# A change to a kernel

A Trainium2 kernel in raw Bass. Each change is traced through the code before it is run; then its result is given, and at the end why.

## The inputs

From the reference program:

~~~python
kernel_name = 'mk_seq_postln_d1_jaxref_r8_f908d2'
_drawn_inputs = setup_inputs
def setup_inputs(seed: int=0):
    np.random.seed(seed)
    _w = jnp.asarray
    def _L0_attn_setup():
        import jax, jax.numpy as jnp
        import numpy as np
        B, S, H, N, D = (2, 256, 128, 16, 64)
        PAD = -30000.0
        key = jax.random.key(seed)
        kx, kqkv, kout, krpe = jax.random.split(key, 4)
        x = jax.random.normal(kx, (B, S, H), jnp.float32)
        qkv = jax.random.normal(kqkv, (H, 3, N, D), jnp.float32) * H ** (-0.5)
        out_w = jax.random.normal(kout, (N, D, H), jnp.float32) * (N * D) ** (-0.5)
        rpe_bias = jax.random.normal(krpe, (N, S), jnp.float32) * 0.02
        return {'x': x, 'qkv': qkv, 'out_w': out_w, 'rpe_bias': rpe_bias}
    _L0_attn_in = _L0_attn_setup()
    def _L0_ffn_setup():
        import jax, jax.numpy as jnp
        import numpy as np
        DIM = 128
        def _reference_tuple_inner(x, W_r, W_k, W_v, mu_r, mu_k):
            B, T, C = x.shape
            x_prev = jnp.concatenate([jnp.zeros((B, 1, C), x.dtype), x[:, :-1, :]], axis=1)
            xr = mu_r * x + (1.0 - mu_r) * x_prev
            xk = mu_k * x + (1.0 - mu_k) * x_prev
            r = jax.nn.sigmoid(jnp.einsum('btc,dc->btd', xr, W_r))
            k = jnp.einsum('btc,dc->btd', xk, W_k)
            k_act = jnp.square(jax.nn.relu(k))
            out = r * jnp.einsum('btc,dc->btd', k_act, W_v)
            new_state = x[:, -1, :]
            return (out, new_state)
        key = jax.random.key(seed)
        ks = jax.random.split(key, 6)
        B, T, C = (8, 256, DIM)
        x = jax.random.normal(ks[0], (B, T, C), dtype=jnp.float32)
        s = 1.0 / np.sqrt(C)
        W_r = jax.random.uniform(ks[1], (C, C), jnp.float32, -s, s)
        W_k = jax.random.uniform(ks[2], (C, C), jnp.float32, -s, s)
        W_v = jax.random.uniform(ks[3], (C, C), jnp.float32, -s, s)
        mu_r = jax.random.uniform(ks[4], (C,), jnp.float32)
        mu_k = jax.random.uniform(ks[5], (C,), jnp.float32)
        return {'x': x, 'W_r': W_r, 'W_k': W_k, 'W_v': W_v, 'mu_r': mu_r, 'mu_k': mu_k}
    _L0_ffn_in = _L0_ffn_setup()
    _d = {'L0_attn_x': _L0_attn_in['x'], 'L0_attn_qkv': _L0_attn_in['qkv'], 'L0_attn_out_w': _L0_attn_in['out_w'], 'L0_attn_rpe_bias': _L0_attn_in['rpe_bias'], 'L0_ffn_W_r': _L0_ffn_in['W_r'], 'L0_ffn_W_k': _L0_ffn_in['W_k'], 'L0_ffn_W_v': _L0_ffn_in['W_v'], 'L0_ffn_mu_r': _L0_ffn_in['mu_r'], 'L0_ffn_mu_k': _L0_ffn_in['mu_k']}
    _x0 = _d['L0_attn_x']
    _d['L0_attn_x'] = jax.random.normal(jax.random.fold_in(jax.random.key(seed), 1), (4, 1024, 128), dtype=_x0.dtype)
    del _x0
    return _d
def setup_inputs(seed=0):
    import zlib
    import numpy as np
    out = dict(_drawn_inputs(seed))
    spreads = {}
    factors = {'L0_attn_rpe_bias': 6.542, 'L0_ffn_W_r': 3.161, 'L0_ffn_mu_r': 6.247}
    for name, (base, spread) in spreads.items():
        noise = np.random.default_rng([zlib.crc32(name.encode()), seed]).standard_normal(out[name].shape)
        drawn = base * np.exp(spread * noise) if base else spread * noise
        out[name] = jnp.asarray(drawn.astype(out[name].dtype))
    for name, factor in factors.items():
        out[name] = (out[name] * factor).astype(out[name].dtype)
    return out
~~~

## The kernel

This version passes the check below. Parts that the changes do not touch are left out, as marked.

~~~python
import concourse.bass as bass
from concourse import mybir
from contextlib import ExitStack
F32 = mybir.dt.float32
F32R = mybir.dt.float32r
ALU = mybir.AluOpType
ACT = mybir.ActivationFunctionType
BATCH, SEQ, C = 4, 1024, 128
HEADS, D, SPAN = 16, 64, 256
P = 128
PAIRS = HEADS // 2
PAIR_STEPS = BATCH * PAIRS
TILES = SEQ // P
GROUP = 4
NEAR = SPAN + P
FAR = SEQ - NEAR
BANK = 512
SHORTEST = 256
MASKED = 30000.0
EPS = 1e-5
SCALE = -(D ** -0.5)
ROWS = [(h, i) for g in range(TILES // GROUP) for h in range(2) for i in range(GROUP * g, GROUP * g + GROUP)]
NROWS = len(ROWS)
LEAD = 4
PSLOTS = 8
def bank_list():
    out = []
    for r, (_, i) in enumerate(ROWS):
        for b0 in range(0, i + 1, 4):
            out.append((r, b0, min(4, i + 1 - b0)))
    return out
def score_at(r):
    if r < NROWS // 2:
        return BANK * (r % 4)
    width = P * (ROWS[r][1] + 1)
    return SEQ * (r % 2) + ((SEQ - width) // 2 if width - BANK < SHORTEST else 0)
def score_end(r):
    return score_at(r) + P * (ROWS[r][1] + 1 if ROWS[r][1] >= GROUP else GROUP)
def rows_since(r):
    return next(k for k in range(1, NROWS)
                if score_at((r - k) % NROWS) < score_end(r) and score_at(r) < score_end((r - k) % NROWS))
BANKS = bank_list()
NBANKS = len(BANKS)
EVACUATOR = "010110010100010101110111"
def evacuated(engine, k):
    return sum(int(c) == engine for c in EVACUATOR[:k + 1])
EVACUATED = [evacuated(engine, NBANKS) for engine in range(2)]
PROJ_SLOTS = (2, 3, 5, 7, 10, 15)
NPROJ = len(PROJ_SLOTS)
OUT_PROJ, LN1_RSTD, LN1 = 0, 1, 2
X1_T, SHIFT = 4, 4
X1_BANK = 4
LATE_SLOT = 8
RK_PROJ, GATE = 9, 11
V_PROJ, LN2_RSTD, LN2 = 12, 15, 15
TILE_MATMULS = (OUT_PROJ, RK_PROJ, V_PROJ)
WIDE = 4
MIX_FAR = (2, 5)
MIX_NEAR = 11
TILE_LAG = PAIRS + 1
CH = 13
INV_READY = (4, 13)
INV_BANK = (5, 21)
def build(nc, x, qkv, out_w, rpe, w_r, w_k, w_v, mu_r, mu_k, out):
    seq_d = nc.dram_tensor("bias_by_distance", (HEADS, 4 * P), F32, kind="Internal").ap()
    toeplitz = bass.AP(seq_d.tensor, 0, [[4 * P, HEADS], [1, P], [1, NEAR]])
    mix_d = nc.dram_tensor("mix_transposed", (PAIR_STEPS, P, SEQ), F32, kind="Internal").ap()
    inv_d = nc.dram_tensor("inverse_sums", (2, 2, 2 * GROUP, P), F32, kind="Internal").ap()
    xt_d = nc.dram_tensor("x_transposed", (BATCH, P, SEQ), F32, kind="Internal").ap()
    x_tiles = x.rearrange("b (t p) c -> p (b t) c", p=P)
    x_rows = x.rearrange("b s c -> (b s) c")
    out_rows = out.rearrange("b s c -> (b s) c")
    qkv_pairs = qkv.rearrange("c m (r h) d -> r c m (h d)", h=2)
    wo_pairs = out_w.rearrange("(r h) d c -> (h d) r c", h=2)
    with ExitStack() as ctx:
        def sb(name, shape, dt=F32):
            return ctx.enter_context(nc.sbuf_tensor(name, shape, dt))
        def ps(name, shape):
            return ctx.enter_context(nc.psum_tensor(name, shape, F32))
        def sem(name):
            return ctx.enter_context(nc.semaphore(name))
        ident = sb("ident", [P, P])
        wo = sb("wo", [P, PAIRS, C])
        w_t = sb("w_t", [P, 3, C])
        mu = sb("mu", [P, 4])
        eps = sb("eps", [P, 1])
        one = sb("one", [P, 1])
        x_cur = sb("x_cur", [P, SEQ])
        w_cur = [sb(f"w_cur{a}", [P, 3, P]) for a in range(2)]
        q_hi, q_lo, k_hi, k_lo = (sb(n, [P, SEQ], F32R) for n in ("q_hi", "q_lo", "k_hi", "k_lo"))
        v_pair = [sb(f"v_pair{a}", [P, TILES, P]) for a in range(2)]
        stacks = [sb(f"stacks{a}", [P, 6, SEQ], F32R) for a in range(2)]
        table = [sb(f"table{a}", [P, 2, SEQ]) for a in range(2)]
# ... lines 94 to 103 left out
        y1 = sb("y1", [P, C])
        o_tile = sb("o_tile", [P, C])
        x1 = sb("x1", [P, C])
        x1_t = sb("x1_t", [P, 1 + SEQ])
        shift = sb("shift", [P, 2, P])
        xr_t = sb("xr_t", [P, P])
        xk_t = sb("xk_t", [P, P])
        gate1, k_act, y2 = xr_t, xk_t, y1
        y3, gate = shift[:, 0, :], shift[:, 1, :]
        stats = sb("stats", [P, 2, 6])
        mv = sb("mv", [P, 2, 2])
        lnv = sb("lnv", [P, 2])
        rstd = sb("rstd", [P, 2])
        mix_last = [stacks[0][:, k, :].bitcast(F32) for k in range(6)] + [table[0][:, 0, :]]
        x_last = x_cur[:, :].rearrange("p (t c) -> p t c", c=C)
        y1_l, x1_l, shr_l, shk_l, xr_l, xk_l, gate_l, k_l = (prob[:, k, :] for k in range(8))
        y3_l, o_l = shr_l, shk_l
        stats_l = sb("stats_last", [P, 2, TILES, 6])
        mv_l = sb("mv_last", [P, 2, TILES, 2])
        lnv_l = sb("lnv_last", [P, 2, TILES])
        rstd_l = sb("rstd_last", [P, 2, TILES])
        x_t = [pt[1][1][:, 2 * b:2 * b + 2, :].rearrange("p a s -> p (a s)") for b in range(1, BATCH)]
        x_in = prob[:, 0:BATCH, :].rearrange("p a (t c) -> p (a t) c", c=C)
        rpe_in = pt[0][0][0:HEADS, 0, 0:SPAN]
        rpe_t = pt[0][0][:, 1, 0:2 * HEADS].rearrange("p (a n) -> p a n", a=2)
# ... lines 129 to 134 left out
        ps_o = ps("ps_o", [P, GROUP * P])
        ps_m = ps("ps_m", [P, 4 * P])
        s_in_x, s_in_w, s_in_rpe, s_in_mu = [sem("in_x_first"), sem("in_x_rest")], sem("in_w"), sem("in_rpe"), sem("in_mu")
        s_const = sem("const")
# ... lines 139 to 171 left out
        s_e1, s_e4, s_e6, s_e8 = sem("out_projected"), sem("x1_transposed"), sem("rk_projected"), sem("v_projected")
        s_chain = sem("tile_chain")
        s_ln = sem("log_var")
        s_rstd = sem("rstd_ready")
        s_x1t = sem("x1_t_ready")
        s_sig = sem("exp_gate")
        s_store = sem("stored")
        last = {k: sem(f"last_{k}") for k in (
            "x_loaded", "mix_loaded", "out_projected", "pair_projected", "part1", "y1", "stats1", "mv1", "ln1",
            "rstd1", "x1", "x1_transposed", "x1_t", "shifted", "xrk", "rk_projected", "relu_k", "k_squared", "gate", "log_gate",
            "v_projected", "y2", "y3", "stats2", "mv2", "ln2", "rstd2", "out", "stored")}
        def drive(step):
            for n in range(PAIR_STEPS):
                step(n, prev=n > 0, tile_too=n >= TILE_LAG, more=n + 1 < PAIR_STEPS)
        def proj_bank(m, c):
            if m == 0:
                return (ps_m[:, :], ps_o[:, :], ps_s[1][:, 0:512], ps_s[1][:, 512:])[c % 4]
            return ps_m[:, :]
        def chunk_of(m, c):
            return (c % 2, c // 2) if m == 0 else (c // 2, c % 2)
        def q_st(h, n):
            return stacks[n % 2][:, 3 * h, :]
        def k_st(h, n, low_part):
            return stacks[n % 2][:, 3 * h + 1 + low_part, :]
        def columns(w):
            return slice(WIDE * P * w, WIDE * P * (w + 1))
        def rows_ahead(n, more, slot):
            if slot + LEAD < NROWS:
                return [(n, slot + LEAD)]
            return [(n + 1, slot + LEAD - NROWS)] if more else []
        block = ctx.enter_context(nc.Block())
        @block.sync
        def _(sp):
            sp.dma_start(rpe_in, rpe).then_inc(s_in_rpe, 16)
            sp.dma_start(x_in[:, 0:TILES, :], x_tiles[:, 0:TILES, :]).then_inc(s_in_x[0], 16)
            sp.dma_start(w_cur[0][:, :, :], qkv_pairs[0, :, :, :]).then_inc(s_w[0], 16)
            sp.dma_start(x_in[:, TILES:, :], x_tiles[:, TILES:, :]).then_inc(s_in_x[1], 16)
            def stack_q(n, h, done, cols=slice(0, SEQ)):
                own, dst = slice(D * h, D * h + D), q_st(h, n)
                sp.dma_start(dst[0:D, cols].bitcast(F32), q_hi[own, cols].bitcast(F32)).then_inc(done, 16)
                sp.dma_start(dst[D:P, cols].bitcast(F32), q_lo[own, cols].bitcast(F32)).then_inc(done, 16)
            def stack_k(n, h, done, cols=slice(0, SEQ)):
                own = slice(D * h, D * h + D)
                for dst, part in ((k_st(h, n, 0), k_hi), (k_st(h, n, 1), k_lo)):
                    for rows in (slice(0, D), slice(D, P)):
                        sp.dma_start(dst[rows, cols].bitcast(F32), part[own, cols].bitcast(F32)).then_inc(done, 16)
            def load_table(n):
                for h in range(2):
                    sp.dma_start(table[n % 2][:, h, 0:NEAR], toeplitz[n % PAIRS * 2 + h, :, :])\
                        .then_inc(s_table[n % 2][h], 16)
# ... lines 222 to 234 left out
            stack_k(0, 0, s_stack[0], second)
            sp.wait_ge(s_xt, BATCH - 1)
            for b in range(1, BATCH):
                sp.dma_start(xt_d[b, :, :], x_t[b - 1]).then_inc(s_xt_dram, 16)
            def load_weights(m):
                sp.wait_ge(s_proj, NPROJ * (m - 1))
                sp.dma_start(w_cur[m % 2][:, :, :], qkv_pairs[m % PAIRS, :, :, :]).then_inc(s_w[m % 2], 16)
            def load_x_transposed(b):
                sp.wait_ge(s_proj, NPROJ * PAIRS * b)
                if b == 1:
                    sp.wait_ge(s_xt_dram, 16 * (BATCH - 1))
                sp.dma_start(x_cur[:, :], xt_d[b, :, :]).then_inc(s_x, 16)
            def store_mix(n, g):
                sp.wait_ge(s_o, 2 * n + g + 2)
                sp.dma_start(mix_d[n, :, GROUP * P * g:GROUP * P * (g + 1)], mix_sb[g][:, :]).then_inc(s_mix_d[g], 16)
            def store_inverse(n, g):
                sp.wait_ge(s_inv_t[g], n + 1)
                sp.dma_start(inv_d[n % 2, g, :, :], inv_t[g][:, :]).then_inc(s_inv_d[g], 16)
            def spread_inverse(n, g):
                sp.wait_ge(s_inv_d[g], 16 * n + 16)
                if n > 0:
                    sp.wait_ge(s_o, 2 * n + g)
                for h in range(2):
                    sums = inv_d[n % 2, g, GROUP * h:GROUP * h + GROUP, :].rearrange("(a i) q -> a (i q)", a=1)
                    sp.dma_start(inv_all[g][D * h:D * h + D, :], sums.broadcast_to([D, GROUP * P]))\
                        .then_inc(s_inv_all[g], 16)
            def tile_loads(e):
                sp.wait_ge(s_chain, CH * e + 1)
                sp.dma_start(x_res[:, :], x_rows[e * P:e * P + P, :]).then_inc(s_xres, 16)
                for g in range(2):
                    sp.wait_ge(s_mix_d[g], 16 * PAIRS * (e // TILES + 1) + 16)
                tiles = mix_d.rearrange("(b r) d (t s) -> b t d r s", r=PAIRS, s=P)
                sp.dma_start(mix_tile[:, :, :], tiles[e // TILES, e % TILES, :, :, :]).then_inc(s_mixt, 16)
            def tile_store(e):
                sp.wait_ge(s_chain, CH * e + 2 * CH)
                sp.dma_start(out_rows[e * P:e * P + P, :], o_tile[:, :]).then_inc(s_store, 16)
            def load_mix_last(first, end):
                for g in range(2):
                    sp.wait_ge(s_mix_d[g], 16 * (PAIR_STEPS - PAIRS + end) + 16)
                for k in range(first, end):
                    sp.dma_start(mix_last[k], mix_d[PAIR_STEPS - PAIRS + k, :, :]).then_inc(last["mix_loaded"], 16)
            def step(n, prev, tile_too, more):
                if more and n > 0:
                    sp.wait_ge(s_biased, NROWS * n + 2)
                if more:
                    load_table(n + 1)
                if n + 2 < PAIR_STEPS:
                    load_weights(n + 2)
                if prev:
# ... lines 284 to 290 left out
                else:
                    sp.wait_ge(s_x, 16 * BATCH)
                    sp.wait_ge(s_proj, NPROJ * PAIR_STEPS)
                    sp.dma_start(x_last, x_tiles[:, TILES * (BATCH - 1):, :]).then_inc(last["x_loaded"], 16)
                    sp.wait_ge(s_biased, NROWS * n + 2)
                    load_mix_last(0, PAIRS - 2)
# ... lines 297 to 303 left out
                        stack_k(n + 1, h, s_stack[h])
                if n + 1 >= TILE_LAG:
                    tile_loads(n + 1 - TILE_LAG)
                if not more:
                    load_mix_last(PAIRS - 2, PAIRS - 1)
                store_mix(n, 0) if more else None
                store_inverse(n, 1)
                if (n + 2) % PAIRS == 0 and n + 2 < PAIR_STEPS:
                    load_x_transposed((n + 2) // PAIRS)
                if tile_too:
                    tile_store(n - TILE_LAG)
            drive(step)
            spread_inverse(PAIR_STEPS - 1, 1)
            tile_store(PAIR_STEPS - TILE_LAG)
            for w in range(TILES // WIDE):
                sp.wait_ge(last["out"], w + 1)
                sp.dma_start(out.rearrange("b (t p) c -> b p t c", p=P)[BATCH - 1, :, WIDE * w:WIDE * (w + 1), :],
                             o_l[:, WIDE * P * w:WIDE * P * (w + 1)].rearrange("p (t c) -> p t c", c=C))\
                    .then_inc(last["stored"], 16)
            sp.wait_ge(last["stored"], 16 * TILES // WIDE)
            sp.wait_ge(s_store, 16 * (BATCH - 1) * TILES + 16)
        @block.gpsimd
        def _(pool):
            pool.memset(ident[:, :], 0.0).then_inc(s_const, 1)
            pool.wait_ge(s_const, 1)
            pool.affine_select(out=ident[:, :], in_=ident[:, :], compare_op=ALU.not_equal, fill=1.0, base=0,
                               pattern=[[-1, P]], channel_multiplier=1).then_inc(s_const, 1)
            pool.memset(above, 1.0).then_inc(s_const, 1)
            pool.wait_ge(s_const, 3)
            pool.affine_select(out=above, in_=above, compare_op=ALU.is_gt, fill=0.0, base=0,
                               pattern=[[P, 2], [-1, SPAN]], channel_multiplier=1).then_inc(s_const, 1)
            for a in range(2):
                pool.memset(table[a][:, :, NEAR:], 0.0).then_inc(s_zero, 1)
            pool.memset(x1_t[:, 0:1], 0.0).then_inc(s_zero, 1)
            pool.memset(eps[:, :], EPS).then_inc(s_zero, 1)
            pool.memset(one[:, :], 1.0).then_inc(s_zero, 1)
            for w in range(TILES // WIDE):
                cols = columns(w)
                pool.wait_ge(last["relu_k"], w + 1)
                nc.gpsimd.tensor_tensor(k_l[:, cols], k_l[:, cols], k_l[:, cols], ALU.mult)\
                    .then_inc(last["k_squared"], 1)
        @block.scalar
        def _(act):
            nc.scalar.preload_act_table_set("natural_log_exp_and_others")
            for a, w in enumerate((w_r, w_k, w_v)):
                act.dma_start(w_raw[:, a, :], w).then_inc(s_in_w, 16)
            act.dma_start(w_cur[1][:, :, :], qkv_pairs[1, :, :, :]).then_inc(s_w[1], 16)
            for a, m in enumerate((mu_r, mu_k)):
                act.dma_start(mu[:, a:a + 1], m.rearrange("(c a) -> c a", a=1)).then_inc(s_in_mu, 16)
            act.dma_start(wo[:, :, :], wo_pairs).then_inc(s_in_w, 16)
            def copy_x(b):
                act.wait_ge(s_setup_t, b + 2)
                nc.scalar.activation(x_t[b - 1], ps_s[0], ACT.Copy).then_inc(s_xt, 1)
            def project(m, c):
                if c == 0 and m > 0:
                    if m == 1:
                        act.wait_ge(s_first, 96)
                    for h in range(2):
                        act.wait_ge(s_stack[h], 96 * m)
                act.wait_ge(s_proj, NPROJ * m + c + 1)
                if c < 4:
                    which, at = chunk_of(m, c)
                    dst, scale = ((q_hi, SCALE), (k_hi, 1.0))[which]
                    half = slice(512 * at, 512 * at + 512)
                    nc.scalar.activation(dst[:, half], proj_bank(m, c), ACT.Copy, scale=scale).then_inc(s_hi, 1)
                else:
                    half = slice(4 * (c - 4), 4 * (c - 4) + 4)
                    if c == 4 and m >= 2:
                        act.wait_ge(s_pv, 2 * m)
                    nc.scalar.activation(v_pair[m % 2][:, half, :],
                                         proj_bank(m, c).rearrange("p (t d) -> p t d", d=P), ACT.Copy).then_inc(s_v, 1)
            def exps(n, r):
                width = P * (ROWS[r][1] + 1)
                act.wait_ge(s_biased, NROWS * n + r + 3)
                if n > 0 and r % (2 * GROUP) == 0:
                    act.wait_ge(s_inv, 2 * n - 1 + r // (2 * GROUP))
                row = prob[:, r % PSLOTS, 0:width]
                nc.scalar.activation(row, row, ACT.Exp, bias=low[:, r:r + 1], scale=-1.0,
                                     accum_out=total[:, r:r + 1]).then_inc(s_exp, 1)
            def evacuate(n, k, tile_too):
# ... lines 384 to 387 left out
                if n == 0 and r == 3 * GROUP:
                    act.wait_ge(s_xt_dram, 16 * (BATCH - 1))
                act.wait_ge(s_tr, NBANKS * (n + 1) + k + 1)
                if k == X1_BANK and tile_too:
                    at = 1 + (n - TILE_LAG) % TILES * P
                    nc.scalar.activation(x1_t[:, at:at + P], ps_t[k % 2][:, P:2 * P], ACT.Copy).then_inc(s_x1t, 1)
                if k == INV_BANK[1]:
# ... lines 395 to 397 left out
                nc.scalar.activation(pt[h][g][:, b0:b0 + nb, P * (i % GROUP):P * (i % GROUP) + P],
                                     ps_t[k % 2][:, 0:nb * P].rearrange("p (b s) -> p b s", s=P),
                                     ACT.Copy).then_inc(s_ev[1], 1)
            def tile_step(n, slot):
                e = n - TILE_LAG
                for which, at in ((0, LN1_RSTD), (1, LN2_RSTD)):
                    if slot == at:
                        act.wait_ge(s_chain, CH * (e + 1) + (3 if which == 0 else 12))
                        nc.scalar.activation(lnv[:, which:which + 1], mv[:, which, 1:2], ACT.Ln,
                                             bias=eps[:, 0:1]).then_inc(s_ln, 1)
                        act.wait_ge(s_ln, 2 * e + which + 1)
                        nc.scalar.activation(rstd[:, which:which + 1], lnv[:, which:which + 1], ACT.Exp,
                                             scale=-0.5).then_inc(s_rstd, 1)
                if slot == RK_PROJ:
                    act.wait_ge(s_e6, e + 1)
                    nc.scalar.activation(gate, ps_m[:, 0:P], ACT.Exp, scale=-1.0)
                    nc.scalar.activation(k_act[:, :], ps_m[:, P:2 * P], ACT.Relu).then_inc(s_sig, 1)
            act.wait_ge(s_setup_t, 2)
            nc.scalar.activation(x_cur[:, SEQ // 2:], ps_s[0][:, SEQ // 2:], ACT.Copy).then_inc(s_x, 16)
# ... lines 417 to 428 left out
            def step(n, prev, tile_too, more):
                for slot in range(NROWS):
                    if more and slot in PROJ_SLOTS:
                        project(n + 1, PROJ_SLOTS.index(slot))
                    if tile_too and slot != RK_PROJ:
                        tile_step(n, slot)
                    for k in range(NBANKS):
                        if BANKS[k][0] == slot and EVACUATOR[k] == "1":
                            evacuate(n, k, tile_too)
                    if tile_too and slot + 1 == RK_PROJ:
                        tile_step(n, RK_PROJ)
                    for row in rows_ahead(n, more, slot):
                        exps(*row)
            drive(step)
            def ln_rstd(which, w):
                tiles = slice(WIDE * w, WIDE * (w + 1))
                act.wait_ge(last[f"mv{which + 1}"], w + 1)
                nc.scalar.activation(lnv_l[:, which, tiles], mv_l[:, which, tiles, 1], ACT.Ln, bias=eps[:, 0:1])\
                    .then_inc(last[f"ln{which + 1}"], 1)
                act.wait_ge(last[f"ln{which + 1}"], w + 1)
                nc.scalar.activation(rstd_l[:, which, tiles], lnv_l[:, which, tiles], ACT.Exp, scale=-0.5)\
                    .then_inc(last[f"rstd{which + 1}"], 1)
            def copy_x1(w):
                cols = columns(w)
                act.wait_ge(s_chain, CH * ((BATCH - 1) * TILES) + 6)
                act.wait_ge(last["x1_transposed"], w + 1)
                nc.scalar.activation(x1_t[:, 1 + cols.start:1 + cols.stop], ps_s[1][:, cols], ACT.Copy)\
                    .then_inc(last["x1_t"], 1)
            def relu_and_gate(w):
                cols = columns(w)
                act.wait_ge(last["rk_projected"], w + 1)
                nc.scalar.activation(k_l[:, cols], ps_t[w][:, :], ACT.Relu).then_inc(last["relu_k"], 1)
                nc.scalar.activation(gate_l[:, cols], ps_s[0][:, cols], ACT.Abs).then_inc(last["gate"], 1)
                act.wait_ge(last["gate"], 4 * w + 1)
                nc.scalar.activation(gate_l[:, cols], gate_l[:, cols], ACT.Exp, scale=-1.0).then_inc(last["gate"], 1)
                act.wait_ge(last["gate"], 4 * w + 2)
                nc.scalar.activation(gate_l[:, cols], gate_l[:, cols], ACT.Ln, bias=one[:, 0:1])\
                    .then_inc(last["gate"], 1)
                act.wait_ge(last["log_gate"], w + 1)
                nc.scalar.activation(gate_l[:, cols], gate_l[:, cols], ACT.Exp).then_inc(last["gate"], 1)
            tile_step(PAIR_STEPS, LN1_RSTD)
            ln_rstd(0, 0)
            act.wait_ge(s_e4, 1)
            at = 1 + (TILES - 1) * P
            nc.scalar.activation(x1_t[:, at:at + P], ps_m[:, 0:P], ACT.Copy).then_inc(s_x1t, 1)
            copy_x1(0)
            ln_rstd(0, 1)
            tile_step(PAIR_STEPS, RK_PROJ)
            copy_x1(1)
            relu_and_gate(0)
            tile_step(PAIR_STEPS, LN2_RSTD)
            relu_and_gate(1)
            ln_rstd(1, 0)
            ln_rstd(1, 1)
        @block.vector
        def _(dve):
# ... lines 485 to 487 left out
            dve.sem_inc(s_o, 1)
            dve.sem_inc(s_chain, CH)
            dve.sem_inc(s_store, 16)
            dve.sem_inc(s_mix_d[0], 16)
            dve.sem_inc(s_mix_d[1], 16)
# ... lines 493 to 500 left out
            def project(m, c):
                dve.wait_ge(s_hi, 4 * m + c + 1)
                which, at = chunk_of(m, c)
                hi, lo, scale = ((q_hi, q_lo, SCALE), (k_hi, k_lo, 1.0))[which]
                half = slice(512 * at, 512 * at + 512)
                nc.vector.scalar_tensor_tensor(out=lo[:, half], in0=proj_bank(m, c), scalar=scale,
                                               in1=hi[:, half].bitcast(F32), op0=ALU.mult, op1=ALU.subtract)\
                    .then_inc(s_lo, 1)
            def bias(n, r):
                h, i = ROWS[r]
                width = P * (i + 1)
                if i % GROUP == 0:
                    dve.wait_ge(s_table[n % 2][h], 16 * (n // 2) + 16)
                before = (r - PSLOTS) % NROWS
                dve.wait_ge(s_tr, NBANKS * (n if before > r else n + 1) + sum(b[0] <= before for b in BANKS))
                dve.wait_ge(s_score, NROWS * n + r + 1)
                nc.vector.tensor_tensor_reduce(prob[:, r % PSLOTS, 0:width],
                                               ps_rows[:, score_at(r):score_at(r) + width],
                                               table[n % 2][:, h, 0:width][:, ::-1], 1.0, 3.0e38, ALU.add, ALU.min,
                                               low[:, r:r + 1]).then_inc(s_biased, 1)
            def invert(n, g):
                rows = slice(2 * GROUP * g, 2 * GROUP * (g + 1))
                dve.wait_ge(s_exp, NROWS * n + 2 * GROUP * (g + 1))
                if n > 0:
                    dve.wait_ge(s_tr, NBANKS * n + INV_BANK[g] + 1)
                nc.vector.reciprocal(inv[:, rows], total[:, rows]).then_inc(s_inv, 1)
            def evacuate(n, k):
                r, b0, nb = BANKS[k]
                h, i = ROWS[r]
                g = i // GROUP
                dve.wait_ge(s_pv, 2 * n + g + 1)
                if n == 0 and r == 3 * GROUP:
                    dve.wait_ge(s_xt_dram, 16 * (BATCH - 1))
                dve.wait_ge(s_tr, NBANKS * (n + 1) + k + 1)
                if k == INV_BANK[0]:
                    if n > 0:
                        dve.wait_ge(s_inv_d[0], 16 * n)
                    nc.vector.tensor_copy(inv_t[0][:, :], ps_t[k % 2][0:2 * GROUP, 3 * P:]).then_inc(s_inv_t[0], 1)
                nc.vector.tensor_copy(pt[h][g][:, b0:b0 + nb, P * (i % GROUP):P * (i % GROUP) + P],
                                      ps_t[k % 2][:, 0:nb * P].rearrange("p (b s) -> p b s", s=P)).then_inc(s_ev[0], 1)
            def store_mix(n, g):
                dve.wait_ge(s_pv, 2 * n + g + 3)
                dve.wait_ge(s_mix_d[g], 16 * n + 16)
                dve.wait_ge(s_inv_all[g], 32 * n + 32)
                nc.vector.tensor_tensor(mix_sb[g][:, :], ps_o[:, :], inv_all[g][:, :], ALU.mult).then_inc(s_o, 1)
            def tile_step(n, slot):
                e = n - TILE_LAG
                def link(ins, k):
                    ins.then_inc(s_chain, 1)
                    dve.wait_ge(s_chain, CH * (e + 1) + k)
                if slot == OUT_PROJ:
                    dve.wait_ge(s_e1, e + 1)
                    dve.wait_ge(s_xres, 16 * e + 16)
                    link(nc.vector.tensor_tensor(y1[:, :], ps_m[:, 0:C], x_res[:, :], ALU.add), 1)
                    link(nc.vector.bn_stats(stats[:, 0, :], y1[:, :]), 2)
                    nc.vector.bn_aggr(mv[:, 0, :], stats[:, 0, :]).then_inc(s_chain, 1)
                if slot == LN1:
                    dve.wait_ge(s_rstd, 2 * e + 1)
                    nc.vector.tensor_scalar(x1[:, :], y1[:, :], mv[:, 0, 0:1], rstd[:, 0:1],
                                            ALU.subtract, ALU.mult).then_inc(s_chain, 1)
                if slot == SHIFT:
                    dve.wait_ge(s_x1t, e + 1)
                    at = e % TILES * P
                    for a in range(2):
                        ins = nc.vector.tensor_scalar(shift[:, a, :], x1_t[:, at:at + P], mu[:, 2 + a:3 + a], None,
                                                      ALU.mult)
                    link(ins, 5)
                    for a, dst in enumerate((xr_t, xk_t)):
                        ins = nc.vector.scalar_tensor_tensor(out=dst[:, :], in0=x1_t[:, 1 + at:1 + at + P], scalar=mu[:, a:a + 1],
                                                             in1=shift[:, a, :], op0=ALU.mult, op1=ALU.add)
                    ins.then_inc(s_chain, 1)
                if slot == RK_PROJ:
                    dve.wait_ge(s_sig, e + 1)
                    nc.vector.tensor_tensor(k_act[:, :], k_act[:, :], k_act[:, :], ALU.mult)
                    nc.vector.tensor_scalar(gate1[:, :], gate, 1.0, None, ALU.add).then_inc(s_chain, 1)
                if slot == GATE:
                    dve.wait_ge(s_chain, CH * (e + 1) + 7)
                    nc.vector.reciprocal(gate, gate1[:, :]).then_inc(s_chain, 1)
                if slot == V_PROJ:
                    dve.wait_ge(s_e8, e + 1)
                    dve.wait_ge(s_chain, CH * (e + 1) + 8)
                    link(nc.vector.tensor_tensor(y2[:, :], ps_m[:, 0:C], gate, ALU.mult), 9)
                    link(nc.vector.tensor_tensor(y3, y2[:, :], x1[:, :], ALU.add), 10)
                    link(nc.vector.bn_stats(stats[:, 1, :], y3), 11)
                    nc.vector.bn_aggr(mv[:, 1, :], stats[:, 1, :]).then_inc(s_chain, 1)
                if slot == LN2:
                    dve.wait_ge(s_rstd, 2 * e + 2)
                    dve.wait_ge(s_store, 16 * e + 16)
                    nc.vector.tensor_scalar(o_tile[:, :], y3, mv[:, 1, 0:1], rstd[:, 1:2],
                                            ALU.subtract, ALU.mult).then_inc(s_chain, 1)
            for c in range(4):
                project(0, c)
            for r in range(LEAD):
                bias(0, r)
            dve.wait_ge(s_wt, 1)
            nc.vector.tensor_copy(w_t[:, :, :], ps_t[0][:, 0:3 * P].rearrange("p (a n) -> p a n", a=3)).then_inc(s_wt, 1)
            dve.wait_ge(s_in_mu, 32)
            nc.vector.tensor_scalar(mu[:, 2:4], mu[:, 0:2], -1.0, 1.0, ALU.mult, ALU.add).then_inc(s_mu, 1)
            def empty_banks(n, slot):
                for k in range(NBANKS):
                    if BANKS[k][0] == slot and EVACUATOR[k] == "0":
                        evacuate(n, k)
            def step(n, prev, tile_too, more):
                for slot in range(NROWS):
                    if slot == LATE_SLOT:
                        empty_banks(n, slot)
                    for row in rows_ahead(n, more, slot):
                        bias(*row)
                    if tile_too and slot == GATE:
                        tile_step(n, slot)
                    if slot in INV_READY:
                        invert(n, INV_READY.index(slot))
                    if more and slot in PROJ_SLOTS[:4]:
                        project(n + 1, PROJ_SLOTS.index(slot))
                    if slot != LATE_SLOT:
                        empty_banks(n, slot)
                    if prev and slot == MIX_FAR[1] + 1:
                        store_mix(n - 1, 1)
                    if slot == MIX_NEAR + 1:
                        store_mix(n, 0)
                    if tile_too and slot != GATE:
                        tile_step(n, slot)
            drive(step)
            def add_residual(w):
                cols = columns(w)
                dve.wait_ge(s_tr, NBANKS * (PAIR_STEPS + 1))
                dve.wait_ge(last["x_loaded"], 16)
                dve.wait_ge(last["out_projected"], w + 1)
                nc.vector.tensor_tensor(y1_l[:, cols], ps_s[0][:, cols], x_cur[:, cols], ALU.add)\
                    .then_inc(last["part1"], 1)
            def each(w):
                return range(WIDE * w, WIDE * (w + 1))
            def norm_stats(which, w, y):
                for t in each(w):
                    ins = nc.vector.bn_stats(stats_l[:, which, t, :], y[:, P * t:P * t + P])
                ins.then_inc(last[f"stats{which + 1}"], 1)
                dve.wait_ge(last[f"stats{which + 1}"], w + 1)
                for t in each(w):
                    ins = nc.vector.bn_aggr(mv_l[:, which, t, :], stats_l[:, which, t, :])
                ins.then_inc(last[f"mv{which + 1}"], 1)
            def normed(which, w, y, dst, done):
                dve.wait_ge(last[f"rstd{which + 1}"], w + 1)
                for t in each(w):
                    ins = nc.vector.tensor_scalar(dst[:, P * t:P * t + P], y[:, P * t:P * t + P],
                                                  mv_l[:, which, t, 0:1], rstd_l[:, which, t:t + 1],
                                                  ALU.subtract, ALU.mult)
                ins.then_inc(done, 1)
            def add_last_pair(w):
                cols = columns(w)
                dve.wait_ge(last["pair_projected"], w + 1)
                dve.wait_ge(last["part1"], w + 1)
                nc.vector.tensor_tensor(y1_l[:, cols], ps_s[1][:, cols], y1_l[:, cols], ALU.add)\
                    .then_inc(last["y1"], 1)
                dve.wait_ge(last["y1"], w + 1)
                norm_stats(0, w, y1_l)
            def shift_tokens(w):
                cols = columns(w)
                dve.wait_ge(last["x1_t"], w + 1)
                for a, dst in enumerate((shr_l, shk_l)):
                    ins = nc.vector.tensor_scalar(dst[:, cols], x1_t[:, cols], mu[:, 2 + a:3 + a], None, ALU.mult)
                ins.then_inc(last["shifted"], 1)
                dve.wait_ge(last["shifted"], w + 1)
                for a, (dst, shifted) in enumerate(((xr_l, shr_l), (xk_l, shk_l))):
                    ins = nc.vector.scalar_tensor_tensor(out=dst[:, cols], in0=x1_t[:, 1 + cols.start:1 + cols.stop],
                                                         scalar=mu[:, a:a + 1], in1=shifted[:, cols],
                                                         op0=ALU.mult, op1=ALU.add)
                ins.then_inc(last["xrk"], 1)
            def log_gate(w):
                cols = columns(w)
                dve.wait_ge(last["gate"], 4 * w + 3)
                nc.vector.scalar_tensor_tensor(out=gate_l[:, cols], in0=ps_s[0][:, cols], scalar=0.0,
                                               in1=gate_l[:, cols], op0=ALU.min, op1=ALU.subtract)\
                    .then_inc(last["log_gate"], 1)
            def gated_sum(w):
                cols = columns(w)
                dve.wait_ge(last["v_projected"], w + 1)
                dve.wait_ge(last["gate"], 4 * w + 4)
                nc.vector.tensor_tensor(y1_l[:, cols], ps_s[1][:, cols], gate_l[:, cols], ALU.mult)\
                    .then_inc(last["y2"], 1)
                dve.wait_ge(last["y2"], w + 1)
                nc.vector.tensor_tensor(y3_l[:, cols], y1_l[:, cols], x1_l[:, cols], ALU.add)\
                    .then_inc(last["y3"], 1)
                dve.wait_ge(last["y3"], w + 1)
                norm_stats(1, w, y3_l)
            for slot in sorted({OUT_PROJ, LN1}):
                tile_step(PAIR_STEPS, slot)
            add_residual(0)
            add_last_pair(0)
            normed(0, 0, y1_l, x1_l, last["x1"])
            store_mix(PAIR_STEPS - 1, 1)
            tile_step(PAIR_STEPS, SHIFT)
            shift_tokens(0)
            add_residual(1)
            add_last_pair(1)
            normed(0, 1, y1_l, x1_l, last["x1"])
            for slot in sorted({RK_PROJ, GATE}):
                tile_step(PAIR_STEPS, slot)
            shift_tokens(1)
            log_gate(0)
            tile_step(PAIR_STEPS, V_PROJ)
            gated_sum(0)
            tile_step(PAIR_STEPS, LN2)
            log_gate(1)
            normed(1, 0, y3_l, o_l, last["out"])
            gated_sum(1)
            normed(1, 1, y3_l, o_l, last["out"])
        @block.tensor
        def _(pe):
            pe.wait_ge(s_const, 2)
            pe.wait_ge(s_in_rpe, 16)
            for a in range(2):
                ins = nc.tensor.transpose(ps_t[0][:, HEADS * a:HEADS * a + HEADS],
                                          pt[0][0][0:HEADS, 0, P * a:P * a + P], ident[0:HEADS, 0:HEADS])
            ins.then_inc(s_rpe_t, 1)
            def transpose_x(b, first=0, end=TILES):
                pe.wait_ge(s_in_x[min(b, 1)], 16)
                if b == 1:
                    pe.wait_ge(s_x_first, 1)
                    pe.wait_ge(s_x, 16)
                if b > 1:
                    pe.wait_ge(s_xt, b - 1)
                for t in range(first, end):
                    ins = nc.tensor.transpose(ps_s[0][:, P * t:P * t + P], x_in[:, TILES * b + t, :], ident[:, :])
                ins.then_inc(s_setup_t, 1)
            transpose_x(0, 0, GROUP)
            transpose_x(0, GROUP, TILES)
            pe.wait_ge(s_rpe_t, 2)
            pe.wait_ge(s_const, 4)
            for a in range(2):
                ins = nc.tensor.matmul(ps_t[1][0:HEADS, 0:SPAN], rpe_t[:, a, :], above[:, a, :],
                                       start=(a == 0), stop=(a == 1))
            ins.then_inc(s_seq_mm, 1)
            def wait_chunk(m, c):
                if 0 <= c < 4:
                    pe.wait_ge(s_lo, 4 * m + c + 1)
                else:
                    pe.wait_ge(s_v, 2 * m + (c - 3 if c > 0 else 0))
            def wait_tile(e, matmuls):
                if matmuls in (0, 1):
                    pe.wait_ge(s_chain, CH * (e + matmuls) + (9 if matmuls == 0 else 1))
                elif matmuls == 2:
                    pe.wait_ge(s_sig, e + 1)
                else:
                    pe.wait_ge(s_chain, CH * (e + 1) + 9)
            def project(m, c, tile_too):
                if c == 0:
                    pe.wait_ge(s_w[m % 2], 16 * (m // 2) + 16)
                    if m == 0:
                        pe.wait_ge(s_x_first, 1)
                    else:
                        pe.wait_ge(s_x, 16 * (m // PAIRS) + 16)
                if m == 0 and c == 2:
                    pe.wait_ge(s_x, 16)
                if m > 0:
                    wait_chunk(m, c - 1)
                elif c >= 4:
                    wait_chunk(m, c - 4)
                if tile_too:
                    wait_tile(m - 1 - TILE_LAG, sum(at < PROJ_SLOTS[c] for at in TILE_MATMULS))
                if c < 4:
                    which, at = chunk_of(m, c)
                    ins = nc.tensor.matmul(proj_bank(m, c), w_cur[m % 2][:, which, :], x_cur[:, 512 * at:512 * at + 512],
                                           start=True, stop=True)
                else:
                    for t in range(4):
                        at = P * (4 * (c - 4) + t)
                        ins = nc.tensor.matmul(proj_bank(m, c)[:, P * t:P * t + P], x_cur[:, at:at + P], w_cur[m % 2][:, 2, :],
                                               start=True, stop=True)
                ins.then_inc(s_proj, 1)
# ... lines 770 to 787 left out
            def transpose(n, r, tile_too):
                pe.wait_ge(s_exp, NROWS * n + r + 1)
                for k in (k for k in range(NBANKS) if BANKS[k][0] == r):
# ... lines 791 to 802 left out
                    if k == X1_BANK and tile_too:
                        pe.wait_ge(s_chain, CH * (n - TILE_LAG + 1) + 4)
                        ins = nc.tensor.transpose(ps_t[k % 2][:, P:2 * P], x1[:, :], ident[:, :])
                    ins.then_inc(s_tr, 1)
            def mix(n, g, first, end):
# ... lines 808 to 814 left out
                for j in range(first, end):
# ... lines 816 to 819 left out
                    if j == final:
                        ins.then_inc(s_pv, 1)
            def tile_step(n, slot, more=False):
                e = n - TILE_LAG
                if more and slot in TILE_MATMULS:
                    wait_chunk(n + 1, sum(at <= slot for at in PROJ_SLOTS) - 1)
                if n == PAIR_STEPS - 1 and slot == OUT_PROJ:
                    pe.wait_ge(s_v, 2 * PAIR_STEPS)
                if slot in TILE_MATMULS:
                    wait_tile(e, TILE_MATMULS.index(slot))
                if slot == OUT_PROJ:
                    pe.wait_ge(s_mixt, 16 * e + 16)
                    for p in range(PAIRS):
                        ins = nc.tensor.matmul(ps_m[:, 0:C], mix_tile[:, p, :], wo[:, p, :],
                                               start=(p == 0), stop=(p == PAIRS - 1))
                    ins.then_inc(s_e1, 1)
                if slot == RK_PROJ:
                    pe.wait_ge(s_chain, CH * (e + 1) + 6)
                    nc.tensor.matmul(ps_m[:, 0:P], xr_t[:, :], w_t[:, 0, :], start=True, stop=True)
                    nc.tensor.matmul(ps_m[:, P:2 * P], w_t[:, 1, :], xk_t[:, :], start=True, stop=True)\
                        .then_inc(s_e6, 1)
                if slot == V_PROJ:
                    pe.wait_ge(s_chain, CH * (e + 1) + 7)
                    nc.tensor.matmul(ps_m[:, 0:C], k_act[:, :], w_t[:, 2, :], start=True, stop=True).then_inc(s_e8, 1)
            pe.sem_inc(s_tr, NBANKS)
            pe.sem_inc(s_pv, 2)
# ... lines 846 to 851 left out
            transpose_x(3)
            pe.wait_ge(s_xt, BATCH - 1)
            pe.wait_ge(s_lo, 4)
            for r in range(LEAD):
# ... lines 856 to 878 left out
            def out_project(w):
                for t in range(WIDE * w, WIDE * (w + 1)):
                    for p in range(PAIRS - 1):
                        ins = nc.tensor.matmul(ps_s[0][:, P * t:P * t + P], mix_last[p][:, P * t:P * t + P],
                                               wo[:, p, :], start=(p == 0), stop=(p == PAIRS - 2))
                ins.then_inc(last["out_projected"], 1)
            def project_last_pair(w):
                pe.wait_ge(s_o, 2 * (PAIR_STEPS - 1) + w + 2)
                for t in range(WIDE):
                    ins = nc.tensor.matmul(ps_s[1][:, P * (WIDE * w + t):P * (WIDE * w + t) + P],
                                           mix_sb[w][:, P * t:P * t + P], wo[:, PAIRS - 1, :], start=True, stop=True)
                ins.then_inc(last["pair_projected"], 1)
            def transpose_x1(w):
                pe.wait_ge(last["x1"], w + 1)
                for t in range(WIDE * w, WIDE * (w + 1)):
                    ins = nc.tensor.transpose(ps_s[1][:, P * t:P * t + P], x1_l[:, P * t:P * t + P], ident[:, :])
                ins.then_inc(last["x1_transposed"], 1)
            def project_rk(w):
                if w == 0:
                    for which in range(2):
                        pe.wait_ge(s_ev[which], EVACUATED[which] * (PAIR_STEPS + 1))
                pe.wait_ge(last["xrk"], w + 1)
                for t in range(WIDE * w, WIDE * (w + 1)):
                    nc.tensor.matmul(ps_s[0][:, P * t:P * t + P], xr_l[:, P * t:P * t + P], w_t[:, 0, :],
                                     start=True, stop=True)
                nc.tensor.matmul(ps_t[w][:, :], w_t[:, 1, :], xk_l[:, columns(w)], start=True, stop=True)\
                    .then_inc(last["rk_projected"], 1)
            def project_v(w):
                pe.wait_ge(last["k_squared"], w + 1)
                for t in range(WIDE * w, WIDE * (w + 1)):
                    ins = nc.tensor.matmul(ps_s[1][:, P * t:P * t + P], k_l[:, P * t:P * t + P], w_t[:, 2, :],
                                           start=True, stop=True)
                ins.then_inc(last["v_projected"], 1)
            tile_step(PAIR_STEPS, OUT_PROJ)
            pe.wait_ge(last["mix_loaded"], 16 * (PAIRS - 1))
            pe.wait_ge(s_biased, NROWS * PAIR_STEPS + 2)
            out_project(0)
            project_last_pair(0)
            mix(PAIR_STEPS - 1, 1, 0, TILES)
            wait_tile((BATCH - 1) * TILES - 1, 1)
            pe.wait_ge(s_chain, CH * (BATCH - 1) * TILES + 4)
            nc.tensor.transpose(ps_m[:, 0:P], x1[:, :], ident[:, :]).then_inc(s_e4, 1)
            transpose_x1(0)
            out_project(1)
            project_last_pair(1)
            pe.wait_ge(s_x1t, (BATCH - 1) * TILES)
            tile_step(PAIR_STEPS, RK_PROJ)
            project_rk(0)
# ... lines 927 to 931 left out
_INS = ['L0_attn_x', 'L0_attn_qkv', 'L0_attn_out_w', 'L0_attn_rpe_bias', 'L0_ffn_W_r', 'L0_ffn_W_k', 'L0_ffn_W_v',
        'L0_ffn_mu_r', 'L0_ffn_mu_k']
def kernel(**inputs):
# ... lines 935 to 940 left out
    for name in _INS:
        a = _np.ascontiguousarray(inputs[name])
        arrays[f"in_{name}"] = a
        args.append(nc.dram_tensor(f"in_{name}", a.shape, _mybir.dt.from_np(a.dtype), kind="ExternalInput").ap())
    shape = inputs['L0_attn_x'].shape
    args.append(nc.dram_tensor("out_y", shape, _mybir.dt.float32, kind="ExternalOutput").ap())
# ... lines 947 to 950 left out
~~~

## The check

Each version is built for the chip and then run in the instruction-level simulator with its race detector on. The run must end, and the outputs must be finite and agree with the reference within bounds. A version can fail by a data race, a semaphore race, a deadlock, NaN or inf, wrong values, a read of memory that it has not written, or a refusal by the build. The simulator fills memory that was never written with NaN and refuses most reads of bytes that still belong to an earlier tile. The race detector takes semaphore waits and drains, with what follows from them, as order. Queue order serves between TensorE's matmuls and transposes, except in the row-tile case below; on another engine it does not order a compute instruction's write after an earlier compute instruction's read, whatever the distance. It also counts as data races, when nothing orders them, two engines on one PSUM bank and 32-partition quadrant, reads included; two matmuls from different row tiles of one tiling mode into one bank and quadrant; and two Pool instructions in which different Q7 cores both read or both write the same 16 partitions, the cores being counted from each operand's start partition. A wait on an engine's compute instruction covers its earlier compute instructions. Most reads of SBUF or PSUM bytes last written under another tensor's name are refused, padding included.

## Change 1, to the kernel above

~~~diff
--- before.py
+++ after.py
@@ -52,7 +52,7 @@
 X1_BANK = 4
 LATE_SLOT = 8
 RK_PROJ, GATE = 9, 11
-V_PROJ, LN2_RSTD, LN2 = 12, 15, 15
+V_PROJ, LN2_STATS, LN2_RSTD = 12, 13, 15
 TILE_MATMULS = (OUT_PROJ, RK_PROJ, V_PROJ)
 WIDE = 4
 MIX_FAR = (2, 5)
@@ -337,6 +337,14 @@
             pool.memset(x1_t[:, 0:1], 0.0).then_inc(s_zero, 1)
             pool.memset(eps[:, :], EPS).then_inc(s_zero, 1)
             pool.memset(one[:, :], 1.0).then_inc(s_zero, 1)
+            for e in range((BATCH - 1) * TILES):
+                pool.wait_ge(s_chain, CH * (e + 1) + 9)
+                nc.gpsimd.tensor_tensor(y3, y2[:, :], x1[:, :], ALU.add).then_inc(s_chain, 1)
+                pool.wait_ge(s_chain, CH * (e + 1) + 12)
+                pool.wait_ge(s_rstd, 2 * e + 2)
+                pool.wait_ge(s_store, 16 * e + 16)
+                nc.gpsimd.tensor_scalar(o_tile[:, :], y3, mv[:, 1, 0:1], rstd[:, 1:2],
+                                        ALU.subtract, ALU.mult).then_inc(s_chain, 1)
             for w in range(TILES // WIDE):
                 cols = columns(w)
                 pool.wait_ge(last["relu_k"], w + 1)
@@ -551,6 +559,7 @@
                 if slot == OUT_PROJ:
                     dve.wait_ge(s_e1, e + 1)
                     dve.wait_ge(s_xres, 16 * e + 16)
+                    dve.wait_ge(s_chain, CH * (e + 1))
                     link(nc.vector.tensor_tensor(y1[:, :], ps_m[:, 0:C], x_res[:, :], ALU.add), 1)
                     link(nc.vector.bn_stats(stats[:, 0, :], y1[:, :]), 2)
                     nc.vector.bn_aggr(mv[:, 0, :], stats[:, 0, :]).then_inc(s_chain, 1)
@@ -579,15 +588,11 @@
                 if slot == V_PROJ:
                     dve.wait_ge(s_e8, e + 1)
                     dve.wait_ge(s_chain, CH * (e + 1) + 8)
-                    link(nc.vector.tensor_tensor(y2[:, :], ps_m[:, 0:C], gate, ALU.mult), 9)
-                    link(nc.vector.tensor_tensor(y3, y2[:, :], x1[:, :], ALU.add), 10)
+                    nc.vector.tensor_tensor(y2[:, :], ps_m[:, 0:C], gate, ALU.mult).then_inc(s_chain, 1)
+                if slot == LN2_STATS:
+                    dve.wait_ge(s_chain, CH * (e + 1) + 10)
                     link(nc.vector.bn_stats(stats[:, 1, :], y3), 11)
                     nc.vector.bn_aggr(mv[:, 1, :], stats[:, 1, :]).then_inc(s_chain, 1)
-                if slot == LN2:
-                    dve.wait_ge(s_rstd, 2 * e + 2)
-                    dve.wait_ge(s_store, 16 * e + 16)
-                    nc.vector.tensor_scalar(o_tile[:, :], y3, mv[:, 1, 0:1], rstd[:, 1:2],
-                                            ALU.subtract, ALU.mult).then_inc(s_chain, 1)
             for c in range(4):
                 project(0, c)
             for r in range(LEAD):
@@ -699,7 +704,7 @@
             log_gate(0)
             tile_step(PAIR_STEPS, V_PROJ)
             gated_sum(0)
-            tile_step(PAIR_STEPS, LN2)
+            tile_step(PAIR_STEPS, LN2_STATS)
             log_gate(1)
             normed(1, 0, y3_l, o_l, last["out"])
             gated_sum(1)
~~~

### Trace

1. The hunks, in order.
- Constants: `V_PROJ, LN2_STATS, LN2_RSTD = 12, 13, 15`. The name `LN2` goes.
- Pool block: a new loop over `e in range((BATCH - 1) * TILES)`. It writes `y3` and `o_tile`, reads `y2`, `x1`, `mv`, `rstd`, waits on `s_chain`, `s_rstd`, `s_store`, and increments `s_chain` twice. It stands before the `last["relu_k"]` / `last["k_squared"]` loop.
- DVE `OUT_PROJ`: a new wait `s_chain >= CH * (e + 1)`.
- DVE `V_PROJ`: only the `y2` multiply stays. Slot `LN2_STATS` waits for count 10 and does `bn_stats` and `bn_aggr`. The old `LN2` block goes with its `s_rstd` and `s_store` waits.
- DVE tail: `tile_step(PAIR_STEPS, LN2_STATS)` replaces `LN2`, in the same place, after `gated_sum(0)`.

2. Names and trip counts. `LN2` has no other use in the printed lines after the tail edit. Tiles run for n = 9..31, giving e = 0..22, and `tile_step(PAIR_STEPS, ...)` gives e = 23. The Pool loop has 3 * 8 = 24 trips, e = 0..23, which matches.

3. Increments of `s_chain` per tile. DVE gives 1 (y1), 2, 3 (stats), 4 (x1), 5 (shift), 6 (xr/xk), 7 (`gate1`), 8 (reciprocal), 9 (y2). Pool gives 10 (y3). DVE gives 11 and 12. Pool gives 13 (o_tile). That is still CH = 13. The base is `dve.sem_inc(s_chain, CH)`, so tile 0 runs from 13 to 26, tile 12 from 169 to 182, and tile 23 from 312 to 325.

4. Can two engines' increments blur a wait? Pool waits for +9 before giving +10, and DVE waits for +10 before +11. Pool waits for +12 before +13, and the next tile's `OUT_PROJ` waits for `CH * (e + 1)`, which for e = 1 is 26, before its y1 gives 27. Each value therefore has one producer.

5. Legality on Pool. All operands are SBUF: `y3 = shift[:, 0, :]`, `y2 = y1`, `x1`, `o_tile`, and the `[P, 1]` scalars `mv` and `rstd`. No PSUM is touched, so the Trainium skill's GPSIMD page, which bars PSUM, is satisfied on that point. All operands start at partition 0 and span 128, so each core stays on its own 16 partitions.

6. Does Pool's y3 write race with earlier readers of `shift[:, 0, :]`? The readers are the DVE multiply-adds up to +6, and Pool's wait for +9 covers them. `gate` is `shift[:, 1, :]`, which is disjoint. `bn_stats` reads y3 after the wait for +10. Pool's own read of y3 comes after +12, which follows its own +10. These close.

7. Does the next tile overwrite anything Pool still reads? y1 is written in `OUT_PROJ` after `CH * (e + 1)`, which includes Pool's +13 of the preceding tile. Later writes of `x1`, `shift` and `mv` on DVE follow that wait. ACT's write of `rstd[:, 1:2]` for the next tile waits for its +12, which follows too. Its write of `rstd[:, 0:1]` is to other bytes than Pool reads.

8. `o_tile`: Pool waits `s_store >= 16 * e + 16`. The seed of 16 serves e = 0, and store e-1 is needed afterwards. SP stores tile e after `CH * e + 2 * CH`, for e = 0 the value 26, which is Pool's +13. Both directions are ordered.

9. Steady state, e = 0, n = 9: DVE slot 12 gives 22, Pool gives 23, DVE slot 13 gives 24 and 25, ACT slot 15 waits for 25 and raises `s_rstd` to 2, Pool gives 26, and SP stores. DVE at step 10 slot 0 waits for 26, with all its producers behind earlier instructions. A middle tile, e = 12, does the same from 178 to 182, with `s_store >= 208` from the store of tile 11, issued one step before. No cycle is found there.

10. Last tile, e = 23. Is the order at the tail compatible with Pool's queue? Pool's queue is: y3 of tile 23 after 312 + 9 = 321, then `pool.wait_ge(s_chain, 324)`, then o_tile, and only then the w loop with `then_inc(last["k_squared"], 1)`.
The DVE queue is: `log_gate(0)`, `tile_step(PAIR_STEPS, V_PROJ)`, `gated_sum(0)`, `tile_step(PAIR_STEPS, LN2_STATS)`.
`V_PROJ` brings the chain to 321 and Pool brings it to 322. The increments to 323 and 324 are in `LN2_STATS`, behind `gated_sum(0)`.

11. What does `gated_sum(0)` need? It begins with `dve.wait_ge(last["v_projected"], w + 1)`, that is 1. That count comes from PE's `project_v(0)`, which begins with `pe.wait_ge(last["k_squared"], w + 1)`, that is 1. The printed incrementer of `last["k_squared"]` is Pool's squaring, which stands behind the wait for 324. The chain is Pool 324 -> DVE `LN2_STATS` -> `gated_sum(0)` -> PE `project_v(0)` -> `k_squared` -> Pool. It closes on itself.

12. Could something break the cycle? The two missing `s_chain` counts come only from DVE's `bn_stats` and `bn_aggr` in that slot. No printed seed raises `last["k_squared"]` or `last["v_projected"]`; the printed seeds are on `s_o`, `s_chain`, `s_store`, `s_mix_d`, `s_tr` and `s_pv`. Some DVE seed lines and the PE tail after `project_rk(0)` are left out, but PE's placement of `project_v(0)` cannot matter, since its own first line waits for `k_squared`. Before the change, Pool had no wait on the chain, so it squared as soon as `relu_k` came, and DVE did o_tile after `gated_sum(0)` without involving Pool.

13. ACT does not rescue it. `relu_and_gate(0)` raises `relu_k` and passes once `log_gate(0)` is done, then `tile_step(PAIR_STEPS, LN2_RSTD)` also waits for 312 + 12 = 324 and halts there as well. SP halts at the store of tile 23, waiting for 325.

14. Weighing. The new accesses in the steady state are ordered by steps 6 to 8, and no race is found before the tail. The cycle in steps 10 and 11 depends on fixed program order on Pool and DVE, so it is met on every schedule. The forecast is a deadlock at the last single tile, with Pool waiting for `s_chain` 324 while the value stays at 322.

Verdict before the run: it deadlocks (chance of passing: 3 in 100).

### Result

The version deadlocked.

~~~text
DeadlockException: Deadlock detected!
simulate(): machine quiescent with 51 timeline(s) still parked — deadlock:
  core 0 I-1397: parked on SemWait { wait: SyncWait { sync_type: semaphore, id: 154, ant_name: Some("tile_chain"), wait_mode: sem_ge_imm, wait_value: Some(325), wait_reg: None }, receive_overhead_ns: 0 }
  core 0 I-1561: parked on SemWait { wait: SyncWait { sync_type: semaphore, id: 154, ant_name: Some("tile_chain"), wait_mode: sem_ge_imm, wait_value: Some(324), wait_reg: None }, receive_overhead_ns: 8 }
  core 0 I-17423: parked on SemWait { wait: SyncWait { sync_type: semaphore, id: 177, ant_name: Some("last_k_squared"), wait_mode: sem_ge_imm, wait_value: Some(1), wait_reg: None }, receive_overhead_ns: 29 }
[cut]
~~~

## Trying a fix

Step 11 found this cycle. I-17423 is PE's wait for `last_k_squared` 1; I-1561, on `tile_chain` 324, is likely Pool's; I-1397 is SP's 325; the rest is cut. DVE must run `LN2_STATS` before `gated_sum(0)`; this keeps both operations on Pool.

~~~diff
--- before.py
+++ after.py
@@ -704,6 +704,6 @@
             log_gate(0)
             tile_step(PAIR_STEPS, V_PROJ)
+            tile_step(PAIR_STEPS, LN2_STATS)
             gated_sum(0)
-            tile_step(PAIR_STEPS, LN2_STATS)
             log_gate(1)
             normed(1, 0, y3_l, o_l, last["out"])
~~~

`LN2_STATS` then needs only Pool's count 322 and gives 323 and 324. ACT reaches `LN2_RSTD` because `log_gate(0)` stays earlier, so Pool gets `s_rstd` 48, writes `o_tile` and goes on to the squares. No count changes. The left-out PE tail could hold a second cycle if its tile `V_PROJ` stood behind `project_v(0)`, and a race hidden by the deadlock could show; both look unlikely. Chance of passing: 91 in 100.

The patched version passed the check.

The run confirms that the swapped tail order ends the deadlock and that the left-out PE tail holds no second ring; the patched version was not run on a chip. The patch cures the fault and keeps both operations on Pool. It puts `gated_sum(0)` behind DVE's wait for tile 23's `y3`. The swap is not the only cure: Pool's first squaring could instead move ahead of tile 23's Pool work, which by the printed lines also opens the ring.

## Why change 1 failed

The deciding rule comes from the code: a wait holds back the later instructions of its queue, here also the only printed increment that the waited-for engine, DVE, needs by way of PE. Before the change, Pool's squaring waited only for `last["relu_k"]`, so the same DVE tail order was harmless. A chip would hang too (not run): the Trainium skill's page on debugging hangs names unsatisfiable semaphore waits as a cause.

The trace in hindsight. The forecast of a deadlock was right, and steps 10 and 11 decided it. Step 12 met left-out DVE seeds and PE lines; the parked wait for 1 settles that no seed raised `last["k_squared"]`. The steady-state ordering of steps 6 to 8 is supported by the patched version, which keeps those accesses and passed with the race detector on.

To carry over. When per-tile work moves onto a queue that also feeds the final phase, trace the last trip against that phase's program order on every engine: a wait placed before the queue's own later increment can close a ring that the earlier trips never form.
